# Replacing always-true separator waits with small dummy engine instructions on Vector and GpSimd, and trimming two implied waits in the attention phase

A Trainium2 kernel in raw Bass, reviewed for correctness before it was run.

## The reference

~~~python
import numpy as np
import jax
import jax.numpy as jnp
def _softmax(x, axis=-1):
    return jax.nn.softmax(x, axis=axis)
def _gelu(x):
    return jax.nn.gelu(x, approximate=True)
def _silu(x):
    return jax.nn.silu(x)
def _sigmoid(x):
    return jax.nn.sigmoid(x)
def _layernorm(x, axis=-1, eps=1e-05):
    m = jnp.mean(x, axis=axis, keepdims=True)
    v = jnp.var(x, axis=axis, keepdims=True)
    return (x - m) / jnp.sqrt(v + eps)
def _scatter_add(tgt, idx, src, axis=0):
    return tgt.at[idx].add(src)
def _segment_sum(src, seg, n):
    return jax.ops.segment_sum(src, seg, n)
kernel_name = 'mk_prb_d1_jaxref_r4_f7141c'
def setup_inputs(seed: int=0):
    np.random.seed(seed)
    _w = jnp.asarray
    def _L0_attn_setup():
        import jax, jax.numpy as jnp
        import numpy as np
        D_MODEL = 256
        STATE = 64
        HEADS = 8
        EXPAND = 2
        INNER = EXPAND * D_MODEL
        HEAD_DIM = INNER // HEADS
        PROJ_OUT = 2 * INNER + 2 * STATE + HEADS
        BATCH, SEQ = (2, 256)
        EPS = 1e-05
        def _layer_norm(x, gamma, beta):
            mu = jnp.mean(x, axis=-1, keepdims=True)
            xc = x - mu
            var = jnp.mean(xc * xc, axis=-1, keepdims=True)
            return xc * jax.lax.rsqrt(var + EPS) * gamma + beta
        def _mamba2(u, W_in, b_in, A_log, D_skip, dt_bias, W_out, b_out):
            B, L, _ = u.shape
            zxbcdt = u @ W_in + b_in
            z = zxbcdt[..., :INNER]
            xs = zxbcdt[..., INNER:2 * INNER].reshape(B, L, HEADS, HEAD_DIM)
            Bm = zxbcdt[..., 2 * INNER:2 * INNER + STATE]
            Cm = zxbcdt[..., 2 * INNER + STATE:2 * INNER + 2 * STATE]
            dt = jax.nn.softplus(zxbcdt[..., 2 * INNER + 2 * STATE:] + dt_bias)
            A = -jnp.exp(A_log)
            decay = jnp.exp(dt * A)
            dtx = dt[..., None] * xs
            def step(h, inp):
                dec_t, dtx_t, B_t, C_t = inp
                h = dec_t[:, :, None, None] * h + dtx_t[..., None] * B_t[:, None, None, :]
                y = jnp.einsum('bhpn,bn->bhp', h, C_t)
                return (h, y)
            h0 = jnp.zeros((B, HEADS, HEAD_DIM, STATE), u.dtype)
            scan_in = (jnp.moveaxis(decay, 1, 0), jnp.moveaxis(dtx, 1, 0), jnp.moveaxis(Bm, 1, 0), jnp.moveaxis(Cm, 1, 0))
            _, ys = jax.lax.scan(step, h0, scan_in)
            y = jnp.moveaxis(ys, 0, 1)
            y = y + D_skip[None, None, :, None] * xs
            y = y.reshape(B, L, INNER) * jax.nn.silu(z)
            return y @ W_out + b_out
        key = jax.random.key(seed)
        ks = jax.random.split(key, 6)
        g = lambda k, shape, sc: jax.random.normal(k, shape, jnp.float32) * sc
        return {'input_tensor': jax.random.normal(ks[0], (BATCH, SEQ, D_MODEL), jnp.float32), 'ln_gamma': jnp.ones((D_MODEL,), jnp.float32), 'ln_beta': jnp.zeros((D_MODEL,), jnp.float32), 'W_in': g(ks[1], (D_MODEL, PROJ_OUT), 0.02), 'b_in': jnp.zeros((PROJ_OUT,), jnp.float32), 'A_log': jnp.log(jnp.arange(1, HEADS + 1, dtype=jnp.float32)), 'D_skip': jnp.ones((HEADS,), jnp.float32), 'dt_bias': g(ks[2], (HEADS,), 0.1), 'W_out': g(ks[3], (INNER, D_MODEL), 0.02), 'b_out': jnp.zeros((D_MODEL,), jnp.float32)}
    _L0_attn_in = _L0_attn_setup()
    def _L0_ffn_setup():
        import jax, jax.numpy as jnp
        import numpy as np
        D_MODEL = 256
        N_HEAD = 16
        HEAD_DIM = D_MODEL // N_HEAD
        D_FF = 1024
        N_EXPERTS = 4
        EPS = 1e-05
        def _layer_norm(x, gamma, beta):
            mu = jnp.mean(x, axis=-1, keepdims=True)
            var = jnp.mean((x - mu) ** 2, axis=-1, keepdims=True)
            return (x - mu) / jnp.sqrt(var + EPS) * gamma + beta
        key = jax.random.key(seed)
        ks = jax.random.split(key, 20)
        f32 = jnp.float32
        sc = 1.0 / np.sqrt(D_MODEL)
        scf = 1.0 / np.sqrt(D_FF)
        return {'src': jax.random.normal(ks[0], (4, 128, D_MODEL), f32), 'Wq': jax.random.normal(ks[1], (D_MODEL, D_MODEL), f32) * sc, 'bq': jnp.zeros((D_MODEL,), f32), 'Wk': jax.random.normal(ks[2], (D_MODEL, D_MODEL), f32) * sc, 'bk': jnp.zeros((D_MODEL,), f32), 'Wv': jax.random.normal(ks[3], (D_MODEL, D_MODEL), f32) * sc, 'bv': jnp.zeros((D_MODEL,), f32), 'Wo': jax.random.normal(ks[4], (D_MODEL, D_MODEL), f32) * sc, 'bo': jnp.zeros((D_MODEL,), f32), 'router_w': jax.random.normal(ks[5], (D_MODEL, 1), f32) * 0.05, 'router_b': jnp.zeros((1,), f32), 'W1': jax.random.normal(ks[6], (N_EXPERTS, D_MODEL, D_FF), f32) * sc, 'b1': jnp.zeros((N_EXPERTS, D_FF), f32), 'W2': jax.random.normal(ks[7], (N_EXPERTS, D_FF, D_MODEL), f32) * scf, 'b2': jnp.zeros((N_EXPERTS, D_MODEL), f32), 'ln1_g': jnp.ones((D_MODEL,), f32), 'ln1_b': jnp.zeros((D_MODEL,), f32), 'ln2_g': jnp.ones((D_MODEL,), f32), 'ln2_b': jnp.zeros((D_MODEL,), f32)}
    _L0_ffn_in = _L0_ffn_setup()
    _d = {'L0_attn_input_tensor': _L0_attn_in['input_tensor'], 'L0_attn_ln_gamma': _L0_attn_in['ln_gamma'], 'L0_attn_ln_beta': _L0_attn_in['ln_beta'], 'L0_attn_W_in': _L0_attn_in['W_in'], 'L0_attn_b_in': _L0_attn_in['b_in'], 'L0_attn_A_log': _L0_attn_in['A_log'], 'L0_attn_D_skip': _L0_attn_in['D_skip'], 'L0_attn_dt_bias': _L0_attn_in['dt_bias'], 'L0_attn_W_out': _L0_attn_in['W_out'], 'L0_attn_b_out': _L0_attn_in['b_out'], 'L0_ffn_Wq': _L0_ffn_in['Wq'], 'L0_ffn_bq': _L0_ffn_in['bq'], 'L0_ffn_Wk': _L0_ffn_in['Wk'], 'L0_ffn_bk': _L0_ffn_in['bk'], 'L0_ffn_Wv': _L0_ffn_in['Wv'], 'L0_ffn_bv': _L0_ffn_in['bv'], 'L0_ffn_Wo': _L0_ffn_in['Wo'], 'L0_ffn_bo': _L0_ffn_in['bo'], 'L0_ffn_router_w': _L0_ffn_in['router_w'], 'L0_ffn_router_b': _L0_ffn_in['router_b'], 'L0_ffn_W1': _L0_ffn_in['W1'], 'L0_ffn_b1': _L0_ffn_in['b1'], 'L0_ffn_W2': _L0_ffn_in['W2'], 'L0_ffn_b2': _L0_ffn_in['b2'], 'L0_ffn_ln1_g': _L0_ffn_in['ln1_g'], 'L0_ffn_ln1_b': _L0_ffn_in['ln1_b'], 'L0_ffn_ln2_g': _L0_ffn_in['ln2_g'], 'L0_ffn_ln2_b': _L0_ffn_in['ln2_b']}
    _x0 = _d['L0_attn_input_tensor']
    _d['L0_attn_input_tensor'] = jax.random.normal(jax.random.fold_in(jax.random.key(seed), 1), (8, 512, 256), dtype=_x0.dtype)
    del _x0
    return _d
def reference(L0_attn_input_tensor, L0_attn_ln_gamma, L0_attn_ln_beta, L0_attn_W_in, L0_attn_b_in, L0_attn_A_log, L0_attn_D_skip, L0_attn_dt_bias, L0_attn_W_out, L0_attn_b_out, L0_ffn_Wq, L0_ffn_bq, L0_ffn_Wk, L0_ffn_bk, L0_ffn_Wv, L0_ffn_bv, L0_ffn_Wo, L0_ffn_bo, L0_ffn_router_w, L0_ffn_router_b, L0_ffn_W1, L0_ffn_b1, L0_ffn_W2, L0_ffn_b2, L0_ffn_ln1_g, L0_ffn_ln1_b, L0_ffn_ln2_g, L0_ffn_ln2_b):
    def _L0_attn_ref(input_tensor, ln_gamma, ln_beta, W_in, b_in, A_log, D_skip, dt_bias, W_out, b_out):
        import jax, jax.numpy as jnp
        import numpy as np
        D_MODEL = 256
        STATE = 64
        HEADS = 8
        EXPAND = 2
        INNER = EXPAND * D_MODEL
        HEAD_DIM = INNER // HEADS
        PROJ_OUT = 2 * INNER + 2 * STATE + HEADS
        BATCH, SEQ = (2, 256)
        EPS = 1e-05
        def _layer_norm(x, gamma, beta):
            mu = jnp.mean(x, axis=-1, keepdims=True)
            xc = x - mu
            var = jnp.mean(xc * xc, axis=-1, keepdims=True)
            return xc * jax.lax.rsqrt(var + EPS) * gamma + beta
        def _mamba2(u, W_in, b_in, A_log, D_skip, dt_bias, W_out, b_out):
            B, L, _ = u.shape
            zxbcdt = u @ W_in + b_in
            z = zxbcdt[..., :INNER]
            xs = zxbcdt[..., INNER:2 * INNER].reshape(B, L, HEADS, HEAD_DIM)
            Bm = zxbcdt[..., 2 * INNER:2 * INNER + STATE]
            Cm = zxbcdt[..., 2 * INNER + STATE:2 * INNER + 2 * STATE]
            dt = jax.nn.softplus(zxbcdt[..., 2 * INNER + 2 * STATE:] + dt_bias)
            A = -jnp.exp(A_log)
            decay = jnp.exp(dt * A)
            dtx = dt[..., None] * xs
            def step(h, inp):
                dec_t, dtx_t, B_t, C_t = inp
                h = dec_t[:, :, None, None] * h + dtx_t[..., None] * B_t[:, None, None, :]
                y = jnp.einsum('bhpn,bn->bhp', h, C_t)
                return (h, y)
            h0 = jnp.zeros((B, HEADS, HEAD_DIM, STATE), u.dtype)
            scan_in = (jnp.moveaxis(decay, 1, 0), jnp.moveaxis(dtx, 1, 0), jnp.moveaxis(Bm, 1, 0), jnp.moveaxis(Cm, 1, 0))
            _, ys = jax.lax.scan(step, h0, scan_in)
            y = jnp.moveaxis(ys, 0, 1)
            y = y + D_skip[None, None, :, None] * xs
            y = y.reshape(B, L, INNER) * jax.nn.silu(z)
            return y @ W_out + b_out
        normed = _layer_norm(input_tensor, ln_gamma, ln_beta)
        out = _mamba2(normed, W_in, b_in, A_log, D_skip, dt_bias, W_out, b_out)
        return input_tensor + out
    def _L0_ffn_ref(src, Wq, bq, Wk, bk, Wv, bv, Wo, bo, router_w, router_b, W1, b1, W2, b2, ln1_g, ln1_b, ln2_g, ln2_b):
        import jax, jax.numpy as jnp
        import numpy as np
        D_MODEL = 256
        N_HEAD = 16
        HEAD_DIM = D_MODEL // N_HEAD
        D_FF = 1024
        N_EXPERTS = 4
        EPS = 1e-05
        def _layer_norm(x, gamma, beta):
            mu = jnp.mean(x, axis=-1, keepdims=True)
            var = jnp.mean((x - mu) ** 2, axis=-1, keepdims=True)
            return (x - mu) / jnp.sqrt(var + EPS) * gamma + beta
        B, T, _ = src.shape
        q = (src @ Wq + bq).reshape(B, T, N_HEAD, HEAD_DIM)
        k = (src @ Wk + bk).reshape(B, T, N_HEAD, HEAD_DIM)
        v = (src @ Wv + bv).reshape(B, T, N_HEAD, HEAD_DIM)
        scale = HEAD_DIM ** (-0.5)
        scores = jnp.einsum('bqhd,bkhd->bhqk', q, k) * scale
        probs = jax.nn.softmax(scores, axis=-1)
        attn = jnp.einsum('bhqk,bkhd->bqhd', probs, v).reshape(B, T, D_MODEL)
        attn = attn @ Wo + bo
        x = _layer_norm(src + attn, ln1_g, ln1_b)
        keys = (x @ router_w + router_b)[..., 0]
        expert_idx = jnp.remainder(jnp.floor(keys).astype(jnp.int32), N_EXPERTS)
        ff_out = jnp.zeros_like(x)
        for e in range(N_EXPERTS):
            h = jax.nn.relu(x @ W1[e] + b1[e])
            y = h @ W2[e] + b2[e]
            ff_out = ff_out + jnp.where((expert_idx == e)[..., None], y, 0.0)
        return _layer_norm(x + ff_out, ln2_g, ln2_b)
    x = L0_attn_input_tensor
    xn = _layernorm(x, axis=-1)
    x = x + _L0_attn_ref(xn, L0_attn_ln_gamma, L0_attn_ln_beta, L0_attn_W_in, L0_attn_b_in, L0_attn_A_log, L0_attn_D_skip, L0_attn_dt_bias, L0_attn_W_out, L0_attn_b_out) + _L0_ffn_ref(xn, L0_ffn_Wq, L0_ffn_bq, L0_ffn_Wk, L0_ffn_bk, L0_ffn_Wv, L0_ffn_bv, L0_ffn_Wo, L0_ffn_bo, L0_ffn_router_w, L0_ffn_router_b, L0_ffn_W1, L0_ffn_b1, L0_ffn_W2, L0_ffn_b2, L0_ffn_ln1_g, L0_ffn_ln1_b, L0_ffn_ln2_g, L0_ffn_ln2_b)
    return x
_drawn_inputs = setup_inputs
def setup_inputs(seed=0):
    import zlib
    import numpy as np
    out = dict(_drawn_inputs(seed))
    spreads = {'L0_attn_ln_gamma': (1.0, 0.2),
     'L0_attn_ln_beta': (0.0, 0.1),
     'L0_attn_b_in': (0.0, 0.1),
     'L0_attn_D_skip': (1.0, 0.2),
     'L0_attn_b_out': (0.0, 0.1),
     'L0_ffn_bq': (0.0, 0.1),
     'L0_ffn_bk': (0.0, 0.1),
     'L0_ffn_bv': (0.0, 0.1),
     'L0_ffn_bo': (0.0, 0.1),
     'L0_ffn_b1': (0.0, 0.1),
     'L0_ffn_b2': (0.0, 0.1),
     'L0_ffn_ln1_g': (1.0, 0.2),
     'L0_ffn_ln1_b': (0.0, 0.1),
     'L0_ffn_ln2_g': (1.0, 0.2),
     'L0_ffn_ln2_b': (0.0, 0.1)}
    factors = {}
    for name, (base, spread) in spreads.items():
        noise = np.random.default_rng([zlib.crc32(name.encode()), seed]).standard_normal(out[name].shape)
        drawn = base * np.exp(spread * noise) if base else spread * noise
        out[name] = jnp.asarray(drawn.astype(out[name].dtype))
    for name, factor in factors.items():
        out[name] = (out[name] * factor).astype(out[name].dtype)
    return out
~~~

## The kernel before

This version passed the check below.

Parts that the change does not touch are left out, as marked.

~~~python
import concourse.bass as bass
from concourse import mybir
from contextlib import ExitStack
FP32 = mybir.dt.float32
BF16 = mybir.dt.bfloat16
I32 = mybir.dt.int32
U32 = mybir.dt.uint32
ALU = mybir.AluOpType
ACT = mybir.ActivationFunctionType
AX = mybir.AxisListType
P = 128
B, T, D = 8, 512, 256
NT = T // P
TILES = B * NT
KD = D // P
H, HD = 16, 16
UH = P // HD
PARTS = 3
PAIRS_Q = (0, 0, 1, 1, 0, 2)
PAIRS_K = (0, 1, 0, 1, 2, 0)
KS = len(PAIRS_Q) * HD
KM = KS + PARTS
SCALE = HD ** -0.5
INNER, STATE, HEADS, PW = 512, 64, 8, 64
PROJ = 2 * INNER + 2 * STATE + HEADS
JI = INNER // P
E, FF = 4, 1024
ETILES = TILES + E - 1
EPS = 1e-5
def wait(eng, sem, value):
    if not isinstance(value, int) or value > 0:
        eng.wait_ge(sem, value)
def apart(core, eng):
    eng.wait_ge(core.begun, 1)
class Steps:
    def __init__(self, eng, sem, base):
        self.eng, self.sem, self.at = eng, sem, base
    def then(self, ins, core=None):
        ins.then_inc(self.sem, 1)
        self.at = self.at + 1
        if core:
            apart(core, self.eng)
        self.eng.wait_ge(self.sem, self.at)
class Core:
    def __init__(self, nc, ctx, ins, out):
        self.nc, self.ctx, self.i, self.out = nc, ctx, ins, out
        self.psum = ctx.enter_context(nc.psum_tensor("psum", [P, 8, 512], FP32))
        self.bank = [self.psum[:, n] for n in range(8)]
        def dram(name, shape, dt=FP32):
            return nc.dram_tensor(name, shape, dt).ap()
        self.xn_dram = dram("xn_scratch", [B * T, D])
        self.nxT_dram = dram("nxT_scratch", [KD, P, B * T])
        self.parts_dram = dram("qk_parts", [2, B, 2, PARTS, P, T], BF16)
        self.rows_dram = dram("max_rows", [2, PARTS, UH * NT, P], BF16)
        self.v_dram = dram("v_scratch", [B * T, H * 2 * HD])
        self.x1_dram = dram("x1_scratch", [B * T, D])
        self.xg_dram = dram("x1_grouped", [ETILES * P, D])
        self.yg_dram = dram("y_grouped", [ETILES * P, D])
        self.r_dram = dram("other_branch", [B * T, D])
        self.begun = self.sem("begun")
        self.ident = self.sb("ident", [P, P])
        self.upper = self.sb("upper", [P, P])
        self.strict = self.sb("strict", [P, P])
        self.ones = self.sb("ones", [P, P])
        self.neg_half = self.sb("neg_half", [P, 8])
        self.dt_all = self.sb("dt_all", [P, TILES, HEADS])
        self.keys = self.sb("keys", [P, TILES])
        self.pos_i = self.sb("pos_i", [P, TILES], U32)
        self.which_i = self.sb("which_i", [P, ETILES], I32)
    def sb(self, name, shape, dt=FP32, ctx=None):
        return (ctx or self.ctx).enter_context(self.nc.sbuf_tensor(name, shape, dt))
    def sem(self, name, ctx=None):
        return (ctx or self.ctx).enter_context(self.nc.semaphore(name))
def row(vector):
    return vector.unsqueeze(0).to_broadcast([P, vector.shape[0]])
def constants(core):
    nc, c = core.nc, core
    with ExitStack() as ctx:
        filled = core.sem("filled", ctx)
        selected = core.sem("selected", ctx)
        zeroed = core.sem("zeroed", ctx)
# ... lines 82 to 86 left out
        @block.sync
        def _(sp):
            sp.wait_ge(zeroed, 1)
            for n in range(5):
                sp.dma_start(c.xg_dram.rearrange("(n t p) d -> n p t d", n=5, p=P)[n], zeros[:]).then_inc(zeroed, 16)
            sp.wait_ge(zeroed, 1 + 5 * 16)
        @block.gpsimd
        def _(pool):
            nc.gpsimd.memset(c.ident[:], 0.0)
            nc.gpsimd.memset(c.upper[:], 1.0)
            nc.gpsimd.memset(c.strict[:], 1.0)
            nc.gpsimd.memset(c.ones[:], 1.0)
            nc.gpsimd.memset(c.neg_half[:], -0.5).then_inc(filled, 1)
            pool.wait_ge(filled, 1)
            nc.gpsimd.affine_select(out=c.ident[:], in_=c.ident[:], compare_op=ALU.not_equal, fill=1.0,
                                    base=0, pattern=[[-1, P]], channel_multiplier=1).then_inc(selected, 1)
            nc.gpsimd.affine_select(out=c.upper[:], in_=c.upper[:], compare_op=ALU.is_ge, fill=0.0,
                                    base=0, pattern=[[1, P]], channel_multiplier=-1).then_inc(selected, 1)
            nc.gpsimd.affine_select(out=c.strict[:], in_=c.strict[:], compare_op=ALU.is_ge, fill=0.0,
                                    base=-1, pattern=[[-1, P]], channel_multiplier=1).then_inc(selected, 1)
            pool.wait_ge(selected, 3)
            nc.gpsimd.memset(c.neg_half[:], -0.5).then_inc(c.begun, 1)
            pool.wait_ge(c.begun, 1)
def project(core):
    nc, c, d = core.nc, core, core.i
    with ExitStack() as ctx:
        sb = lambda name, shape, dt=FP32: core.sb(name, shape, dt, ctx)
        sem = lambda name: core.sem(name, ctx)
        x = sb("x", [P, 2, NT, D])
        xn = sb("xn", [P, 2, NT, D])
        nx = sb("nx", [P, 2, NT, D])
        xnT = sb("xnT", [P, KD, T])
        nxT = sb("nxT", [P, 2, KD, T])
        wq, wk, wv = (sb(n, [P, KD, D]) for n in ("wq", "wk", "wv"))
        wdt = sb("wdt", [P, KD, HEADS])
        bq, bk, g_ln = (sb(n, [P, KD]) for n in ("bq", "bk", "g_ln"))
        bv = sb("bv", [P, D])
        full = sb("qk_full", [P, 4, T])
        rest = sb("qk_rest", [P, 4, T])
        parts = sb("qk_parts_sb", [P, 4, PARTS, T], BF16)
        v = sb("v_padded", [P, NT, H, 2 * HD])
        stats = sb("stats", [P, 2, NT, 6])
        mv = sb("mv", [P, 2, NT, 2])
        ve = sb("ve", [P, 2, NT])
# ... lines 131 to 159 left out
        WEIGHTS = 9 * 16
# ... lines 161 to 205 left out
        def _(dve):
            nc.vector.memset(v[:, :, :, HD:2 * HD], 1.0)
            dve.wait_ge(w_in, WEIGHTS - 16)
            STEPS = 6
# ... lines 210 to 212 left out
            def batch(b, i, p):
                step = Steps(dve, dve_step, STEPS * b)
                dve.wait_ge(x_in[p], 16 * (i + 1))
                for half, (src, dst) in enumerate(((x, xn), (xn, nx))):
# ... lines 217 to 231 left out
                    step.then(ins)
                    nc.vector.tensor_copy(ve[:, half, 0:1], ve[:, half, 0:1]).then_inc(xn_ready if half == 0 else nx_ready, 1)
            def rests(b):
                for j in range(4):
# ... lines 236 to 238 left out
                    dve.wait_ge(rest_ready, 8 * b + 2 * j + 1)
                    nc.vector.tensor_tensor(rest[:, j], full[:, j], parts[:, j, 0], ALU.subtract).then_inc(rest_ready, 1)
                    dve.wait_ge(rest_ready, 8 * b + 2 * j + 2)
                    nc.vector.tensor_copy(parts[:, j, 1], rest[:, j]).then_inc(mid_ready, 1)
# ... lines 243 to 261 left out
        def _(pool):
            def powers(b):
                for half in range(2):
                    pool.wait_ge(ln_var, 2 * b + half + 1)
                    nc.gpsimd.tensor_tensor(rstd[:, half], ve[:, half], c.neg_half[:, 0:NT], ALU.pow).then_inc(ln_rstd, 1)
            def lows(b):
                for j in range(4):
                    pool.wait_ge(mid_ready, 4 * b + j + 1)
                    nc.gpsimd.tensor_tensor(parts[:, j, 2], rest[:, j], parts[:, j, 1], ALU.subtract).then_inc(low_ready, 1)
            powers(0)
            with pool.Fori(0, B - 1) as b:
# ... lines 273 to 343 left out
JOBS = {1: ["OT3-"], 3: ["aT0-"], 4: ["aT1-", "neg1"], 5: ["OT0"], 7: ["Wo0-"], 8: ["Wo1-"], 9: ["OT1"],
        12: ["neg0+"], 13: ["OT2"]}
STEPS_B = 16
# ... lines 347 to 354 left out
def attend(core):
    nc, c, d = core.nc, core, core.i
    with ExitStack() as ctx:
        sb = lambda name, shape, dt=FP32: core.sb(name, shape, dt, ctx)
        sem = lambda name: core.sem(name, ctx)
        qs = sb("q_stack", [P, 4, UH, T], BF16)
        ks = sb("k_stack", [P, 4, UH, T], BF16)
        v = sb("v_tiles", [P, 2, NT, H * 2 * HD])
        probs = sb("probs", [P, 2, 4, T])
        nmax = sb("nmax", [P, 2, UH * NT])
        nrow = sb("nrow", [UH * NT, P])
        nrest = sb("nrest", [UH * NT, P])
        nparts = sb("nparts", [UH * NT, PARTS, P], BF16)
        oT = sb("oT", [P, 2, T])
        rsum = sb("rsum", [P, NT, 4])
# ... lines 370 to 390 left out
        rows_in = [sem(f"rows_in{n}") for n in range(2)]
        s1_ready = sem("s1_ready")
        max_done = sem("max_done")
        s2_ready = sem("s2_ready")
        exp_done = sem("exp_done")
        pv_done = sem("pv_done")
        oT_ready = sem("oT_ready")
        job_ready = sem("job_ready")
# ... lines 399 to 419 left out
        LOADS = 2 * len(PAIRS_Q) * 16
        last_ord = 10 * B
        @block.sync
        def _(sp):
            def stack(b, hf, p):
                for dst, pairs, n in ((qs, PAIRS_Q, 0), (ks, PAIRS_K, 1)):
                    for r, part in enumerate(pairs):
                        sp.dma_start(dst[HD * r:HD * r + HD, 2 * p + hf],
                                     c.parts_dram[n, b, hf, part].rearrange("(h e) t -> e h t", e=HD)
                                     ).then_inc(stack_in[2 * p + hf], 16)
            def rest(b, p):
                sp.dma_start(v[:, p], v_tiles[b]).then_inc(v_in[p], 16)
                sp.dma_start(xnb[:, p], xn_tiles[b]).then_inc(xn_in[p], 16)
            stack(0, 0, 0)
            sp.dma_start(wo[:], d["L0_ffn_Wo"].rearrange("(k p) n -> p k n", p=P)).then_inc(w_in, 16)
            for dst, name in ((bo, "bo"), (g1, "ln1_g"), (b1, "ln1_b")):
                sp.dma_start(dst[:], row(d["L0_ffn_" + name])).then_inc(w_in, 16)
            sp.dma_start(rw[:], row(d["L0_ffn_router_w"].rearrange("d o -> (d o)"))).then_inc(w_in, 16)
            with nc.allow_non_contiguous_dma(reason="one number"):
                sp.dma_start(rb[:], row(d["L0_ffn_router_b"])).then_inc(w_in, 16)
            stack(0, 1, 0)
            rest(0, 0)
            def body(b, p):
                wait(sp, s2_ready, 32 * b - 16)
                stack(b + 1, 0, 1 - p)
                wait(sp, s2_ready, 32 * b)
                stack(b + 1, 1, 1 - p)
                apart(core, sp)
                wait(sp, pv_done, 16 * b)
                wait(sp, res_done, 2 * b)
                rest(b + 1, 1 - p)
            body(0, 0)
            with sp.Fori(0, (B - 2) // 2) as i:
                body(2 * i + 1, 1)
                body(2 * i + 2, 0)
        @block.tensor
        def _(pe):
            pe.wait_ge(w_in, 6 * 16)
            def s1(b, hf, p, q, head):
                n = (2 * b + hf) * UH * NT + head * NT
                if head == 0:
                    pe.wait_ge(stack_in[2 * p + hf], LOADS * (q + 1))
                for t in range(NT):
                    wait(pe, max_done, n + t - 1)
                    nc.tensor.matmul(c.bank[t % 2], qs[0:KS, 2 * p + hf, head, bass.ts(t, P)],
                                     ks[0:KS, 2 * p + hf, head], start=True, stop=True).then_inc(s1_ready, 1)
            def s2(b, p, s):
                hf, g, k = s // 8, s // 4 % 2, s % 4
                if s % 8 == 0:
                    pe.wait_ge(rows_in[hf], 16 * (b + 1))
# ... lines 470 to 476 left out
            def pv(b, p, q, s):
# ... lines 478 to 483 left out
                for j in range(4):
                    ins = nc.tensor.matmul(c.bank[6][32 * j:32 * j + 32], v[:, p, k, bass.ts(s // 4 * 4 + j, 32)],
                                           probs[:, s % 2, j], start=k == 0, stop=k == 3)
                ins.then_inc(pv_done, 1)
            def job(name, n, b):
                wait(pe, job_taken, n)
                if name[:2] == "OT":
                    g = 4 * b + int(name[2]) - (4 if name[-1] == "-" else 0)
                    pe.wait_ge(oT_ready, g + 1)
                    for t in range(NT):
# ... lines 494 to 499 left out
                elif name[:2] == "Wo":
                    half = int(name[2])
                    pe.wait_ge(aT_ready, 2 * b)
                    for t in (2 * half, 2 * half + 1):
                        for k in range(KD):
                            ins = nc.tensor.matmul(c.bank[7][:, bass.ts(t % 2, D)], aT[:, k, bass.ts(t, P)], wo[:, k],
                                                   start=k == 0, stop=k == KD - 1)
                else:
                    hf = int(name[3])
                    u = 2 * b + 1 if hf else 2 * b + 2
                    pe.wait_ge(max_done, UH * NT * (u + 1))
                    ins = nc.tensor.transpose(c.bank[7][0:UH * NT, 0:P], nmax[:, hf], c.ident[:])
                ins.then_inc(job_ready, 1)
            for head in range(UH):
                s1(0, 0, 0, 0, head)
            job("neg0+", 0, -1)
            for head in range(4):
                s1(0, 1, 0, 0, head)
            def body(b, p, q, first=False, last=False):
                jobs = Jobs(b, first, last)
                for s in range(STEPS_B):
# ... lines 521 to 523 left out
                    elif not last:
                        w = s - 4
                        s1(b + 1, w // UH, 1 - p, q + p, w % UH)
                    if s == 0 and not first:
                        pv(b - 1, 1 - p, q - (1 - p), STEPS_B - 1)
# ... lines 529 to 543 left out
        def _(act):
            def job(name, n, b):
# ... lines 546 to 552 left out
                else:
                    u = 2 * b + 1 if name[3] == "1" else 2 * b + 2
                    wait(act, rows_made, u)
                    nc.scalar.copy(nrow[:], c.bank[7][0:UH * NT, 0:P]).then_inc(job_taken, 1)
            def out_copy(g, half):
                act.wait_ge(pv_done, 4 * (g + 1))
                wait(act, group_done, g - 1)
                nc.scalar.copy(oT[:, half], c.bank[6][:]).then_inc(oT_ready, 1)
            act.wait_ge(set_up, 2)
            job("neg0+", 0, -1)
            def body(b, first=False, last=False):
                jobs = Jobs(b, first, last)
                for s in range(STEPS_B):
                    wait(act, pv_done, 16 * b + s - 1)
                    for pair in range(2):
                        act.wait_ge(s2_ready, 2 * (16 * b + s) + pair + 1)
# ... lines 569 to 585 left out
        def _(dve):
            nc.vector.memset(junk[:], 0.0).then_inc(set_up, 1)
            dve.wait_ge(w_in, 6 * 16)
            def maxima(b, hf, head):
                n = (2 * b + hf) * UH * NT + head * NT
                for t in range(NT):
                    dve.wait_ge(s1_ready, n + t + 1)
                    nc.vector.tensor_reduce(nmax[:, hf, head * NT + t:head * NT + t + 1], c.bank[t % 2], axis=AX.X,
                                            op=ALU.max, negate=True).then_inc(max_done, 1)
            def group(name, n, b):
# ... lines 596 to 598 left out
                nc.vector.reciprocal(rsum[:], o[:, :, :, HD]).then_inc(recip_done, 1)
                dve.wait_ge(recip_done, 4 * b + g + 1 - (4 if name[-1] == "-" else 0))
                nc.vector.tensor_tensor(
                    attn[:, :, bass.ts(g, 4 * HD)].rearrange("p t (j e) -> p t j e", j=4),
                    o[:, :, :, 0:HD], rsum[:].unsqueeze(3).to_broadcast([P, NT, 4, HD]), ALU.mult).then_inc(job_taken, 1)
                dve.wait_ge(job_taken, n + 1)
                nc.vector.tensor_copy(junk[0:1, 0:1], junk[0:1, 0:1]).then_inc(group_done, 1)
# ... lines 606 to 616 left out
            def finish(b, s):
# ... lines 618 to 627 left out
                if s == 10:
                    dve.wait_ge(rstd_ready, b + 1)
                    wait(dve, x1_ready, 2 * b)
                    for t in range(NT):
                        ins = nc.vector.tensor_scalar(norm[:, t], res[:, t], mv[:, t, 0:1], rstd[:, t:t + 1],
                                                      ALU.subtract, ALU.mult)
                    ins.then_inc(norm_ready, 1)
                if s == 14:
                    dve.wait_ge(x1_ready, 2 * b + 2)
                    for t in range(NT):
                        ins = nc.vector.tensor_tensor_reduce(out=product[:, t], in0=x1[:, t], in1=rw[:], scale=1.0, scalar=0.0,
                                                             op0=ALU.mult, op1=ALU.add, accum_out=kt[:, t:t + 1])
                    step.at = 3 * b + 2
                    step.then(ins)
                    nc.vector.tensor_scalar(c.keys[:, bass.ts(b, NT)], kt[:], rb[:], None, ALU.add).then_inc(keys_done, 1)
            for head in range(UH):
                maxima(0, 0, head)
            for head in range(4):
                maxima(0, 1, head)
            def body(b, p, first=False, last=False):
                jobs = Jobs(b, first, last)
                for s in range(STEPS_B):
                    if s < 4:
                        maxima(b, 1, 4 + s)
                    elif not last:
                        maxima(b + 1, (s - 4) // UH, (s - 4) % UH)
                    for name, n in jobs.of[s]:
                        job(name, n, b, p)
# ... lines 656 to 658 left out
            with dve.Fori(0, (B - 2) // 2) as i:
                body(2 * i + 1, 1)
                body(2 * i + 2, 0)
            body(B - 1, 1, last=True)
            jobs = Jobs(B, tail=True)
            for s in range(STEPS_B):
                for name, n in jobs.of[s]:
                    job(name, n, B, 0)
                finish(B - 1, s)
            dve.wait_ge(keys_done, B)
        @block.gpsimd
        def _(pool):
            nc.gpsimd.memset(ks[KS:KM], 1.0).then_inc(set_up, 1)
            pool.wait_ge(w_in, 6 * 16)
            def rows(u, b, hf, p):
                step = Steps(pool, pool_step, 3 * u)
                ord_ = 0 if isinstance(b, int) and b == 0 and hf == 0 else (10 * b - 4 + (3 if hf else -2))
                if isinstance(b, int) and b == 0 and hf == 1:
                    ord_ = 1
                if isinstance(b, int) and b == 1 and hf == 0:
                    ord_ = 4
                apart(core, pool)
                pool.wait_ge(job_taken, ord_ + 1)
                wait(pool, rows_in[hf], 16 * b)
                step.then(nc.gpsimd.tensor_copy(nparts[:, 0], nrow[:]))
                step.then(nc.gpsimd.tensor_tensor(nrest[:], nrow[:], nparts[:, 0], ALU.subtract), core)
                step.then(nc.gpsimd.tensor_copy(nparts[:, 1], nrest[:]))
                nc.gpsimd.tensor_tensor(nparts[:, 2], nrest[:], nparts[:, 1], ALU.subtract).then_inc(rows_made, 1)
                apart(core, pool)
                pool.wait_ge(rows_made, u + 1)
                pool.wait_ge(s1_ready, UH * NT * (u + 1))
                pool.dma_start(c.rows_dram[hf].rearrange("a r q -> r a q"), nparts[:]).then_inc(rows_out, 16)
                apart(core, pool)
                pool.wait_ge(rows_out, 16 * (u + 1))
                pool.dma_start(qs[KS:KM, 2 * p + hf].rearrange("a h t -> a (h t)"),
                               c.rows_dram[hf].rearrange("a r q -> a (r q)")).then_inc(rows_in[hf], 16)
            def add_bias(b, p, q):
                pool.wait_ge(xn_in[p], 16 * (q + 1))
                nc.gpsimd.tensor_tensor(xnb[:, p], xnb[:, p], bo[:].unsqueeze(1).to_broadcast([P, NT, D]),
                                        ALU.add).then_inc(xnb_ready, 1)
            def finish(b):
                pool.wait_ge(ve_ready, b + 1)
                nc.gpsimd.tensor_tensor(rstd[:], ve[:], c.neg_half[:, 0:NT], ALU.pow).then_inc(rstd_ready, 1)
                pool.wait_ge(norm_ready, b + 1)
                wait(pool, x1_out, 16 * b)
                wait(pool, keys_done, b)
                nc.gpsimd.tensor_tensor(x1[:], norm[:], g1[:].unsqueeze(1).to_broadcast([P, NT, D]), ALU.mult).then_inc(x1_ready, 1)
                pool.wait_ge(x1_ready, 2 * b + 1)
                nc.gpsimd.tensor_tensor(x1[:], x1[:], b1[:].unsqueeze(1).to_broadcast([P, NT, D]), ALU.add).then_inc(x1_ready, 1)
                apart(core, pool)
                pool.wait_ge(x1_ready, 2 * b + 2)
                pool.dma_start(x1_tiles[b], x1[:]).then_inc(x1_out, 16)
            rows(0, 0, 0, 0)
            def body(b, p, q, first=False, last=False):
                rows(2 * b + 1, b, 1, p)
                add_bias(b, p, q)
                if not first:
                    finish(b - 1)
                if not last:
                    rows(2 * b + 2, b + 1, 0, 1 - p)
            body(0, 0, 0, first=True)
            with pool.Fori(0, (B - 2) // 2) as i:
                body(2 * i + 1, 1, i)
                body(2 * i + 2, 0, i + 1)
            body(B - 1, 1, B // 2 - 1, last=True)
            finish(B - 1)
            pool.wait_ge(x1_out, 16 * B)
def route(core):
    nc, c = core.nc, core
    with ExitStack() as ctx:
        sb = lambda name, shape, dt=FP32: core.sb(name, shape, dt, ctx)
        sem = lambda name: core.sem(name, ctx)
        whole = sb("whole", [P, TILES], I32)
# ... lines 732 to 734 left out
        run = sb("run", [P, 2, E, TILES])
        at = sb("at", [P, E, TILES])
        caps = sb("caps", [P, E])
        caps_i = sb("caps_i", [P, E], I32)
# ... lines 739 to 757 left out
        def _(dve):
# ... lines 759 to 761 left out
            step.then(nc.vector.tensor_tensor(above[:], fl[:], c.keys[:], ALU.is_gt))
            step.then(nc.vector.tensor_tensor(fl[:], fl[:], above[:], ALU.subtract))
            step.then(nc.vector.tensor_copy(whole[:], fl[:]))
            step.then(nc.vector.tensor_scalar(whole[:], whole[:], E - 1, None, ALU.bitwise_and))
# ... lines 766 to 784 left out
            for e in range(1, E):
                step.then(nc.vector.tensor_tensor(start[:, e:e + 1], start[:, e - 1:e], caps[:, e - 1:e], ALU.add))
            step.then(nc.vector.tensor_tensor(run[:, 1 - a], run[:, a], totals, ALU.subtract))
            step.then(nc.vector.tensor_tensor(at[:], within, run[:, 1 - a], ALU.add))
            step.then(nc.vector.tensor_tensor(at[:], at[:], start[:].unsqueeze(2).to_broadcast([P, E, TILES]), ALU.add))
            step.then(nc.vector.tensor_tensor(at[:], at[:], one_hot[:], ALU.mult))
            step.then(nc.vector.tensor_reduce(pos[:], at[:].rearrange("p e t -> p t e"), axis=AX.X, op=ALU.add))
            step.then(nc.vector.tensor_scalar(pos[:], pos[:], -1.0, None, ALU.add))
            nc.vector.tensor_copy(c.pos_i[:], pos[:]).then_inc(pos_ready, 1)
# ... lines 794 to 800 left out
        @block.tensor
        def _(pe):
            pe.wait_ge(hot, 1)
            nc.tensor.matmul(c.bank[0][:, 0:E * TILES], c.upper[:], one_hot[:].rearrange("p e t -> p (e t)"), start=True, stop=True)
            nc.tensor.matmul(c.bank[1][:, 0:E * TILES], c.ones[:], one_hot[:].rearrange("p e t -> p (e t)"), start=True,
                             stop=True).then_inc(counted, 1)
        @block.sync
        def _(sp):
            def load(b, p):
                sp.dma_start(x1[:, p], x1_tiles[b]).then_inc(x1_in[p], 16)
            load(0, 0)
            load(1, 1)
            with sp.Fori(0, B // 2 - 1) as i:
                for p in range(2):
                    sp.wait_ge(scattered[p], 16 * NT * (i + 1))
                    load(2 * i + 2 + p, p)
        @block.gpsimd
        def _(pool):
            nc.gpsimd.iota(first_i[:], pattern=[[P, ETILES]], base=0, channel_multiplier=0).then_inc(iota_done, 1)
            pool.wait_ge(pos_ready, 1)
            def scatter(b, i, p):
                apart(core, pool)
                if p == 0:
                    wait(pool, scattered[1], 16 * NT * i)
                else:
                    pool.wait_ge(scattered[0], 16 * NT * (i + 1))
                nc.gpsimd.tensor_copy(idx[:], c.pos_i[:, bass.ts(b, NT)]).then_inc(idx_done, 1)
                apart(core, pool)
                pool.wait_ge(idx_done, b + 1)
                pool.wait_ge(x1_in[p], 16 * (i + 1))
                for t in range(NT):
                    pool.indirect_dma_start(c.xg_dram, bass.IndirectOffsetOnAxis(ap=idx[:, t:t + 1], axis=0),
                                            x1[:, p, t], None).then_inc(scattered[p], 16)
            scatter(0, 0, 0)
            scatter(1, 0, 1)
            with pool.Fori(1, B // 2) as i:
                for p in range(2):
                    scatter(2 * i + p, i, p)
            for p in range(2):
                pool.wait_ge(scattered[p], 16 * NT * B // 2)
def experts(core):
    nc, c, d = core.nc, core, core.i
    with ExitStack() as ctx:
        sb = lambda name, shape, dt=FP32: core.sb(name, shape, dt, ctx)
        sem = lambda name: core.sem(name, ctx)
        NH, KF = FF // 512, FF // P
        w1 = sb("w1", [P, E, KD, FF])
        w2 = sb("w2", [P, E, KF, D])
        b1 = sb("b1e", [P, E, FF])
        b2 = sb("b2e", [P, E, D])
        g2, be2 = sb("g2", [P, D]), sb("be2", [P, D])
        xg = sb("xg", [P, 4, D])
# ... lines 853 to 873 left out
        LAST = ETILES - 1
        UN = 4
        def loop(eng, body):
            for i in range(UN):
                body(i, i, 0)
            with eng.Fori(1, (ETILES - 3) // UN) as j:
                for n in range(UN):
                    body(UN * j + n, n, j)
# ... lines 882 to 966 left out
        def _(dve):
# ... lines 968 to 975 left out
            def tail(i, n):
# ... lines 977 to 987 left out
                wait(dve, y_r, 2 * i - 2)
                step.then(nc.vector.tensor_scalar(norm[:, n % 2], res[:], mv[:, 0:1], rstd[:], ALU.subtract, ALU.mult))
            bias(0)
            def body(i, n, j):
# ... lines 992 to 996 left out
        def _(pool):
            pool.wait_ge(w_in, 16 * 18)
            def body(i, n, j):
                pool.wait_ge(ve_r, i + 1)
                nc.gpsimd.tensor_tensor(rstd[:], ve[:], c.neg_half[:, 0:1], ALU.pow).then_inc(rstd_r, 1)
                pool.wait_ge(dve_step, 4 * i + 4)
                wait(pool, y_out[n % 2], 16 * (2 * j + n // 2))
                nc.gpsimd.tensor_tensor(y[:, n % 2], norm[:, n % 2], g2[:], ALU.mult).then_inc(y_r, 1)
                pool.wait_ge(y_r, 2 * i + 1)
                nc.gpsimd.tensor_tensor(y[:, n % 2], y[:, n % 2], be2[:], ALU.add).then_inc(y_r, 1)
            loop(pool, body)
def collect(core):
    nc, c = core.nc, core
    with ExitStack() as ctx:
        sb = lambda name, shape, dt=FP32: core.sb(name, shape, dt, ctx)
        sem = lambda name: core.sem(name, ctx)
        y = sb("y_c", [P, 2, NT, D])
        r = sb("r_c", [P, 2, NT, D])
        o = sb("o_c", [P, 2, NT, D])
        idx = sb("idx_c", [P, 2, NT], U32)
        gathered = [sem("gathered0"), sem("gathered1")]
        r_in = [sem("r_in0"), sem("r_in1")]
        idx_done, added = sem("idx_done_c"), sem("added")
        out_done = [sem("out_done0"), sem("out_done1")]
        block = ctx.enter_context(nc.Block())
        r_tiles = c.r_dram.rearrange("(b t p) d -> b p t d", t=NT, p=P)
        out_tiles = c.out.rearrange("b (t p) d -> b p t d", p=P)
        def loop(eng, body):
            for b in range(2):
                body(b, b, 0)
            with eng.Fori(1, B // 2) as i:
                for p in range(2):
                    body(2 * i + p, p, i)
        @block.gpsimd
        def _(pool):
            def body(b, p, i):
                apart(core, pool)
                wait(pool, gathered[p], 16 * NT * i)
                wait(pool, added, b - 1)
                nc.gpsimd.tensor_copy(idx[:, p], c.pos_i[:, bass.ts(b, NT)]).then_inc(idx_done, 1)
                apart(core, pool)
                pool.wait_ge(idx_done, b + 1)
                for t in range(NT):
                    pool.indirect_dma_start(y[:, p, t], None, c.yg_dram,
                                            bass.IndirectOffsetOnAxis(ap=idx[:, p, t:t + 1], axis=0)).then_inc(gathered[p], 16)
            loop(pool, body)
        @block.vector
        def _(dve):
            def body(b, p, i):
                dve.wait_ge(gathered[p], 16 * NT * (i + 1))
                dve.wait_ge(r_in[p], 16 * (i + 1))
                wait(dve, out_done[p], 16 * i)
                nc.vector.tensor_tensor(o[:, p], y[:, p], r[:, p], ALU.add).then_inc(added, 1)
            loop(dve, body)
        @block.scalar
        def _(act):
            def body(b, p, i):
                act.wait_ge(added, b + 1)
                act.dma_start(out_tiles[b], o[:, p]).then_inc(out_done[p], 16)
            loop(act, body)
            for p in range(2):
                act.wait_ge(out_done[p], 16 * B // 2)
        @block.sync
        def _(sp):
# ... lines 1061 to 1064 left out
def mamba(core):
    nc, c, d = core.nc, core, core.i
    with ExitStack() as ctx:
# ... lines 1068 to 1093 left out
        BT = sb("BT", [STATE, P])
        CT = sb("CT", [P, 2, P])
# ... lines 1096 to 1098 left out
        L = sb("L", [P, 2, HEADS, P])
        E2 = sb("E2", [P, 2, JI, P])
        Gm = sb("Gm", [P, P])
        M = sb("M", [P, 2, HEADS, P])
        CE = sb("CE", [P, 2, JI, P])
# ... lines 1104 to 1107 left out
        HB = sb("HB", [P, JI, P])
# ... lines 1109 to 1122 left out
        W_LOADS = 17
        x_t = d["L0_attn_input_tensor"].rearrange("b (t p) d -> (b t) p d", p=P)
        xn_t = c.xn_dram.rearrange("(i p) d -> i p d", p=P)
        r_t = c.r_dram.rearrange("(i p) d -> i p d", p=P)
        def chunks(eng, body):
            for n in range(NT):
                body(n, 0, n)
# ... lines 1130 to 1311 left out
        def _(dve):
# ... lines 1313 to 1345 left out
            v.tensor_tensor(a_all[:], c.dt_all[:], a_row[:].unsqueeze(1).to_broadcast([P, TILES, HEADS]),
                            ALU.mult).then_inc(set_done, 1)
            H0 = step.at
            def front_a(i, n):
# ... lines 1350 to 1361 left out
                v.tensor_tensor(dtx[:, p], xs[:].rearrange("p (h e) -> p h e", h=HEADS),
                                c.dt_all[:, bass.ds(i, 1)].rearrange("p o h -> p (o h)").unsqueeze(2).to_broadcast([P, HEADS, PW]),
                                ALU.mult).then_inc(dtx_r, 1)
            def front_b(i, n):
                p = n % 2
                dve.wait_ge(g_mm, i + 1)
                v.tensor_tensor(Gm[:], c.bank[1][:, 3 * P:4 * P], c.upper[:], ALU.mult).then_inc(Gm_r, 1)
                dve.wait_ge(Gm_r, i + 1)
                dve.wait_ge(L_r, i + 1)
                v.tensor_tensor(M[:, p], L[:, p], Gm[:].unsqueeze(1).to_broadcast([P, HEADS, P]), ALU.mult).then_inc(M_r, 1)
                dve.wait_ge(E_r, i + 1)
                v.tensor_tensor(CE[:, p], E2[:, p], CT[:, p].unsqueeze(1).to_broadcast([P, JI, P]), ALU.mult).then_inc(CE_r, 1)
                dve.wait_ge(th_r, i + 1)
                v.scalar_tensor_tensor(out=gate[:, p], in0=th[:], scalar=1.0, in1=z[:], op0=ALU.add,
                                       op1=ALU.mult).then_inc(gate_r, 1)
            st_before = 0
            front_a(0, 0)
            front_b(0, 0)
            def body(i, b, n):
# ... lines 1381 to 1387 left out
                wait(dve, out_mm, i)
                v.tensor_tensor(yg[:], c.bank[7].rearrange("p (j t) -> p j t", t=P), gate[:, n % 2], ALU.mult).then_inc(yg_r, 1)
                if n < NT - 1:
                    own = c.bank[3][:, 0:JI * PW].rearrange("p (j e) -> p j e", j=JI)
# ... lines 1392 to 1395 left out
                    else:
                        v.tensor_tensor(Hs[:], Hs[:], E2[:, n % 2, :, P - 1:P].to_broadcast([P, JI, PW]),
                                        ALU.mult).then_inc(h_step, 1)
                        dve.wait_ge(h_step, H0 + 2 * b + n)
                        v.tensor_tensor(Hs[:], Hs[:], own, ALU.add).then_inc(h_r, 1)
# ... lines 1401 to 1408 left out
        def _(pool):
            pool.wait_ge(set_done, 1)
            g = nc.gpsimd
            def front(i, b, n):
                p = n % 2
                wait(pool, e_mm, i - 1)
                g.tensor_tensor(aU[:, p], c.upper[:].unsqueeze(1).to_broadcast([P, HEADS, P]),
                                a_all[:, bass.ds(i, 1)].rearrange("p o h -> p (o h)").unsqueeze(2).to_broadcast([P, HEADS, P]),
                                ALU.mult).then_inc(aU_r, 1)
                pool.wait_ge(xs_r, i + 1)
                wait(pool, y_mm, i - 1)
                g.tensor_tensor(xsD[:, p], xs[:].rearrange("p (h e) -> p h e", h=HEADS),
                                d_row[:].unsqueeze(2).to_broadcast([P, HEADS, PW]), ALU.mult).then_inc(xsD_r, 1)
                pool.wait_ge(dtx_r, i + 1)
                pool.wait_ge(L_r, i + 1)
                g.tensor_tensor(wdtx[:, p], dtx[:, p], L[:, p, :, P - 1:P].to_broadcast([P, HEADS, PW]), ALU.mult).then_inc(wdtx_r, 1)
                pool.wait_ge(xr_in[p], 32 * (2 * b + n // 2 + 1))
                wait(pool, r_r, i - 1)
# ... lines 1427 to 1444 left out
_INS = ['L0_attn_input_tensor', 'L0_attn_ln_gamma', 'L0_attn_ln_beta', 'L0_attn_W_in', 'L0_attn_b_in',
# ... lines 1446 to 1449 left out
def kernel(**inputs):
# ... lines 1451 to 1455 left out
    for name in _INS:
        a = np.ascontiguousarray(inputs[name])
        arrays["in_" + name] = a
        ins[name] = nc.dram_tensor("in_" + name, a.shape, mybir.dt.from_np(a.dtype), kind="ExternalInput").ap()
    out = nc.dram_tensor("out_0", (B, T, D), FP32, kind="ExternalOutput").ap()
# ... lines 1461 to 1464 left out
~~~

## The change

The change drops the `begun` semaphore and the `apart` waits on it. In their place `settle` issues a one-element instruction on the engine itself, after the real wait and before the dependent instruction or DMA. It removes two waits that other waits already imply: `pv_done` on the sync queue and `s1_ready` on GpSimd. The two GpSimd copies that split the negated row maxima into bf16 parts become multiplications by `c.ones`, so that sequence uses `tensor_tensor` only.

~~~diff
--- before.py
+++ after.py
@@ -29,19 +29,22 @@
 EPS = 1e-5
 def wait(eng, sem, value):
     if not isinstance(value, int) or value > 0:
         eng.wait_ge(sem, value)
-def apart(core, eng):
-    eng.wait_ge(core.begun, 1)
+def settle(core, eng):
+    if eng is core.nc.vector:
+        eng.memset(core.pad_dve[:], 0.0)
+    else:
+        eng.tensor_tensor(core.pad_pool[:], core.ones[0:1, 0:1], core.ones[0:1, 0:1], ALU.mult)
 class Steps:
     def __init__(self, eng, sem, base):
         self.eng, self.sem, self.at = eng, sem, base
     def then(self, ins, core=None):
         ins.then_inc(self.sem, 1)
         self.at = self.at + 1
+        self.eng.wait_ge(self.sem, self.at)
         if core:
-            apart(core, self.eng)
-        self.eng.wait_ge(self.sem, self.at)
+            settle(core, core.nc.vector)
 class Core:
     def __init__(self, nc, ctx, ins, out):
         self.nc, self.ctx, self.i, self.out = nc, ctx, ins, out
         self.psum = ctx.enter_context(nc.psum_tensor("psum", [P, 8, 512], FP32))
@@ -56,9 +59,10 @@
         self.x1_dram = dram("x1_scratch", [B * T, D])
         self.xg_dram = dram("x1_grouped", [ETILES * P, D])
         self.yg_dram = dram("y_grouped", [ETILES * P, D])
         self.r_dram = dram("other_branch", [B * T, D])
-        self.begun = self.sem("begun")
+        self.pad_dve = self.sb("pad_dve", [1, 1])
+        self.pad_pool = self.sb("pad_pool", [1, 1])
         self.ident = self.sb("ident", [P, P])
         self.upper = self.sb("upper", [P, P])
         self.strict = self.sb("strict", [P, P])
         self.ones = self.sb("ones", [P, P])
@@ -104,10 +108,8 @@
                                     base=0, pattern=[[1, P]], channel_multiplier=-1).then_inc(selected, 1)
             nc.gpsimd.affine_select(out=c.strict[:], in_=c.strict[:], compare_op=ALU.is_ge, fill=0.0,
                                     base=-1, pattern=[[-1, P]], channel_multiplier=1).then_inc(selected, 1)
             pool.wait_ge(selected, 3)
-            nc.gpsimd.memset(c.neg_half[:], -0.5).then_inc(c.begun, 1)
-            pool.wait_ge(c.begun, 1)
 def project(core):
     nc, c, d = core.nc, core, core.i
     with ExitStack() as ctx:
         sb = lambda name, shape, dt=FP32: core.sb(name, shape, dt, ctx)
@@ -443,10 +445,8 @@
                 wait(sp, s2_ready, 32 * b - 16)
                 stack(b + 1, 0, 1 - p)
                 wait(sp, s2_ready, 32 * b)
                 stack(b + 1, 1, 1 - p)
-                apart(core, sp)
-                wait(sp, pv_done, 16 * b)
                 wait(sp, res_done, 2 * b)
                 rest(b + 1, 1 - p)
             body(0, 0)
             with sp.Fori(0, (B - 2) // 2) as i:
@@ -676,21 +676,19 @@
                 if isinstance(b, int) and b == 0 and hf == 1:
                     ord_ = 1
                 if isinstance(b, int) and b == 1 and hf == 0:
                     ord_ = 4
-                apart(core, pool)
                 pool.wait_ge(job_taken, ord_ + 1)
                 wait(pool, rows_in[hf], 16 * b)
-                step.then(nc.gpsimd.tensor_copy(nparts[:, 0], nrow[:]))
-                step.then(nc.gpsimd.tensor_tensor(nrest[:], nrow[:], nparts[:, 0], ALU.subtract), core)
-                step.then(nc.gpsimd.tensor_copy(nparts[:, 1], nrest[:]))
+                step.then(nc.gpsimd.tensor_tensor(nparts[:, 0], nrow[:], c.ones[0:UH * NT], ALU.mult))
+                step.then(nc.gpsimd.tensor_tensor(nrest[:], nrow[:], nparts[:, 0], ALU.subtract))
+                step.then(nc.gpsimd.tensor_tensor(nparts[:, 1], nrest[:], c.ones[0:UH * NT], ALU.mult))
                 nc.gpsimd.tensor_tensor(nparts[:, 2], nrest[:], nparts[:, 1], ALU.subtract).then_inc(rows_made, 1)
-                apart(core, pool)
                 pool.wait_ge(rows_made, u + 1)
-                pool.wait_ge(s1_ready, UH * NT * (u + 1))
+                settle(core, nc.gpsimd)
                 pool.dma_start(c.rows_dram[hf].rearrange("a r q -> r a q"), nparts[:]).then_inc(rows_out, 16)
-                apart(core, pool)
                 pool.wait_ge(rows_out, 16 * (u + 1))
+                settle(core, nc.gpsimd)
                 pool.dma_start(qs[KS:KM, 2 * p + hf].rearrange("a h t -> a (h t)"),
                                c.rows_dram[hf].rearrange("a r q -> a (r q)")).then_inc(rows_in[hf], 16)
             def add_bias(b, p, q):
                 pool.wait_ge(xn_in[p], 16 * (q + 1))
@@ -704,10 +702,10 @@
                 wait(pool, keys_done, b)
                 nc.gpsimd.tensor_tensor(x1[:], norm[:], g1[:].unsqueeze(1).to_broadcast([P, NT, D]), ALU.mult).then_inc(x1_ready, 1)
                 pool.wait_ge(x1_ready, 2 * b + 1)
                 nc.gpsimd.tensor_tensor(x1[:], x1[:], b1[:].unsqueeze(1).to_broadcast([P, NT, D]), ALU.add).then_inc(x1_ready, 1)
-                apart(core, pool)
                 pool.wait_ge(x1_ready, 2 * b + 2)
+                settle(core, nc.gpsimd)
                 pool.dma_start(x1_tiles[b], x1[:]).then_inc(x1_out, 16)
             rows(0, 0, 0, 0)
             def body(b, p, q, first=False, last=False):
                 rows(2 * b + 1, b, 1, p)
@@ -818,17 +816,17 @@
         def _(pool):
             nc.gpsimd.iota(first_i[:], pattern=[[P, ETILES]], base=0, channel_multiplier=0).then_inc(iota_done, 1)
             pool.wait_ge(pos_ready, 1)
             def scatter(b, i, p):
-                apart(core, pool)
                 if p == 0:
                     wait(pool, scattered[1], 16 * NT * i)
                 else:
                     pool.wait_ge(scattered[0], 16 * NT * (i + 1))
+                settle(core, nc.gpsimd)
                 nc.gpsimd.tensor_copy(idx[:], c.pos_i[:, bass.ts(b, NT)]).then_inc(idx_done, 1)
-                apart(core, pool)
                 pool.wait_ge(idx_done, b + 1)
                 pool.wait_ge(x1_in[p], 16 * (i + 1))
+                settle(core, nc.gpsimd)
                 for t in range(NT):
                     pool.indirect_dma_start(c.xg_dram, bass.IndirectOffsetOnAxis(ap=idx[:, t:t + 1], axis=0),
                                             x1[:, p, t], None).then_inc(scattered[p], 16)
             scatter(0, 0, 0)
@@ -1029,14 +1027,14 @@
                     body(2 * i + p, p, i)
         @block.gpsimd
         def _(pool):
             def body(b, p, i):
-                apart(core, pool)
                 wait(pool, gathered[p], 16 * NT * i)
                 wait(pool, added, b - 1)
+                settle(core, nc.gpsimd)
                 nc.gpsimd.tensor_copy(idx[:, p], c.pos_i[:, bass.ts(b, NT)]).then_inc(idx_done, 1)
-                apart(core, pool)
                 pool.wait_ge(idx_done, b + 1)
+                settle(core, nc.gpsimd)
                 for t in range(NT):
                     pool.indirect_dma_start(y[:, p, t], None, c.yg_dram,
                                             bass.IndirectOffsetOnAxis(ap=idx[:, p, t:t + 1], axis=0)).then_inc(gathered[p], 16)
             loop(pool, body)
~~~

## The check

The check is the build for the chip, then a run in the instruction-level simulator with its race detector on. The run must end, and the outputs must be finite and agree with the reference within bounds. The ways it can end:

A. it passes
B. a data race: two accesses to the same memory (SBUF, PSUM or DRAM) that nothing orders, a PSUM bank conflict among them
C. a semaphore race: a wait that different increments can meet, or an increment or clear that is not ordered with a wait and can change what the wait sees
D. deadlock or hang: instructions wait on each other for ever, whether the build finds the cycle, the simulator stops, or the run times out
E. NaN or inf turns up in an output or on the way
F. wrong values: finite, but they differ from the reference by more than the check allows
G. a read of memory that was never written or still holds another tile's data, or an access out of bounds
H. the build refuses the kernel: no space, an operand or instruction that the hardware rules do not allow, or a check of the builder such as low-precision accumulation
I. the chip stops the program with an error

## The review, before the run

**Removed `pv_done` wait (sync, `attend`).** `rest(b + 1, 1 - p)` overwrites `v[:, 1-p]` and `xnb[:, 1-p]`, last used by batch b-1. What remains is `wait(sp, res_done, 2 * b)`.
- The residual of batch b-1 needs its `Wo0-` and `Wo1-` jobs, at s = 7 and 8 of body b.
- On TensorE these follow every `pv` of batch b-1, including step 15, which runs at s = 0 of body b.
- `OT3-` also needs `oT_ready` up to 4b, and `out_copy` gives that only after `pv_done >= 16b`.

So `res_done >= 2b` carries the reads of `v` with it. For b = 0 both waits were skipped and buffer 1 is fresh. Safe.

**Removed `s1_ready` wait (GpSimd, `rows`).** The second DMA writes `qs[KS:KM, 2p+hf]`, partitions 96 to 98, which `s2` of batch b-2 read.
- `pool.wait_ge(job_taken, ord_ + 1)` follows ScalarE's copy into `nrow`, which follows a TensorE transpose behind `max_done >= 32(u+1)`.
- That transpose is later in TensorE's stream than `s2` of batch b-2, and later than every `s1` of unit u.
- Jobs are serialised by `wait(pe, job_taken, n)`, so no other increment can stand in.

Reuse of `rows_dram[hf]` is still held by `wait(pool, rows_in[hf], 16 * b)`. TensorE's own `rows_in` wait for the previous batch precedes the next `neg` job. Safe.

**Counts.** `rows` still calls `step.then` three times for `Steps(pool, pool_step, 3 * u)`. `rows_made` gains 1 and `rows_out` 16 per unit. `settle` increments nothing, so no later threshold moves, and it adds no wait that could block. No visible use of `begun` or `apart` remains.

**Order in `Steps.then`.** The wait now comes first and the dummy second. Before each new `pad_dve` write, Vector waits on an instruction issued after the previous one. These writes are ordered.

**`pad_pool`, the place of least trust.** Nothing reads it, but it is written repeatedly.
- In `rows`, the settle before the first DMA and the settle after `rows_out` are separated only by a DMA's semaphore.
- In `collect`, body(0)'s second settle and body(1)'s first have no effective wait between them. `gathered[1]` and `added` both have threshold 0.

This is a write after a write, from one engine, one instruction form and one partition. The same Q7 core therefore handles both. The GPSIMD page of the Trainium skill warns about a Pool instruction reading partitions that a *different* core wrote, which is not this case. The dummy reads `c.ones`, not its pad, so there is no same-engine read after write. A detector that demands a semaphore for any same-engine overlap would still object. `product[:, t]`, a scratch output with one slot per t, weakly hints that the author has avoided such overlaps before.

**Engine test.** `eng is core.nc.vector` relies on the attribute returning the same object each time. If it did not, Vector would write `pad_pool` as well.

**Constants.** `c.ones` is set before the `filled` increment. GpSimd waits on that, and the block ends after `selected` reaches 3. The deleted second memset of `neg_half` only repeated the first. Safe.

**Shapes and dtypes.** `c.ones[0:UH * NT]` is [32, 128], matching `nrow` and `nparts[:, 0]`. Mixed fp32/bf16 `tensor_tensor` already existed in `nparts[:, 2]`. All inputs start at partition 0.

**Numerics.** Multiplying by 1.0 is exact before the bf16 rounding, and the remainders are taken from the stored part. The three-part split is unchanged.

**Space.** Two [1, 1] tensors cost a few bytes per partition.

**Scatter and gather indices.** `idx` is still overwritten only after the `scattered` or `gathered`/`added` waits, and the DMAs still follow `idx_done`. Safe.

Chances: A 57%, B 31%, C 3%, D 1%, E 1%, F 2%, G 1%, H 3%, I 1%.

Forecast: A

## The result

The version failed with a data race.

~~~text
RaceCondition: Single-core race (core 0)
WRITE(pad_pool) without proper synchronization with prior op WRITE(pad_pool) which is Pool instruction #68, but this WRITE is only synchronized with Pool instructions through #67.
Prior Instruction I-5526 :  PL TensorTensor wait:S[rows_made]>=1 out=[dt.float32@pad_pool_set:[[1, 1], [1, 1]]] in=[dt.float32@ones_set:[[128, 1], [1, 1]], dt.float32@ones_set:[[128, 1], [1, 1]]] op=AluOpType.mult 
Current Instruction I-5529 :  PL TensorTensor wait:S[rows_out]>=16 out=[dt.float32@pad_pool_set:[[1, 1], [1, 1]]] in=[dt.float32@ones_set:[[128, 1], [1, 1]], dt.float32@ones_set:[[128, 1], [1, 1]]] op=AluOpType.mult 
~~~

## The repair

A later version passed the same check. Against the failing version:

~~~diff
--- before.py
+++ after.py
@@ -25,22 +25,24 @@
 PROJ = 2 * INNER + 2 * STATE + HEADS
 JI = INNER // P
 E, FF = 4, 1024
 ETILES = TILES + E - 1
 EPS = 1e-5
 def wait(eng, sem, value):
     if not isinstance(value, int) or value > 0:
         eng.wait_ge(sem, value)
 def settle(core, eng):
+    cell = core.pad[:, core.pads:core.pads + 1]
+    core.pads += 1
     if eng is core.nc.vector:
-        eng.memset(core.pad_dve[:], 0.0)
+        eng.memset(cell, 0.0)
     else:
-        eng.tensor_tensor(core.pad_pool[:], core.ones[0:1, 0:1], core.ones[0:1, 0:1], ALU.mult)
+        eng.tensor_tensor(cell, core.ones[0:1, 0:1], core.ones[0:1, 0:1], ALU.mult)
 class Steps:
     def __init__(self, eng, sem, base):
         self.eng, self.sem, self.at = eng, sem, base
     def then(self, ins, core=None):
         ins.then_inc(self.sem, 1)
         self.at = self.at + 1
         self.eng.wait_ge(self.sem, self.at)
         if core:
             settle(core, core.nc.vector)
@@ -54,20 +56,19 @@
         self.xn_dram = dram("xn_scratch", [B * T, D])
         self.nxT_dram = dram("nxT_scratch", [KD, P, B * T])
         self.parts_dram = dram("qk_parts", [2, B, 2, PARTS, P, T], BF16)
         self.rows_dram = dram("max_rows", [2, PARTS, UH * NT, P], BF16)
         self.v_dram = dram("v_scratch", [B * T, H * 2 * HD])
         self.x1_dram = dram("x1_scratch", [B * T, D])
         self.xg_dram = dram("x1_grouped", [ETILES * P, D])
         self.yg_dram = dram("y_grouped", [ETILES * P, D])
         self.r_dram = dram("other_branch", [B * T, D])
-        self.pad_dve = self.sb("pad_dve", [1, 1])
-        self.pad_pool = self.sb("pad_pool", [1, 1])
+        self.pad, self.pads = self.sb("pad", [1, 128]), 0
         self.ident = self.sb("ident", [P, P])
         self.upper = self.sb("upper", [P, P])
         self.strict = self.sb("strict", [P, P])
         self.ones = self.sb("ones", [P, P])
         self.neg_half = self.sb("neg_half", [P, 8])
         self.dt_all = self.sb("dt_all", [P, TILES, HEADS])
         self.keys = self.sb("keys", [P, TILES])
         self.pos_i = self.sb("pos_i", [P, TILES], U32)
         self.which_i = self.sb("which_i", [P, ETILES], I32)
~~~

## Why

**The fault.** `settle` on GpSimd always writes the same cell:

`eng.tensor_tensor(core.pad_pool[:], core.ones[0:1, 0:1], core.ones[0:1, 0:1], ALU.mult)`

The instruction carries no `then_inc`, so no wait can name its completion. With no drain between two such writes, a later GpSimd compute instruction has to increment a semaphore, and GpSimd has to wait on it, directly or through another engine, before the second write.

**The pair in the message.** Both instructions come from `rows(0, 0, 0, 0)`. With u = 0, `pool.wait_ge(rows_made, u + 1)` gives the `rows_made` threshold 1, and `pool.wait_ge(rows_out, 16 * (u + 1))` gives the `rows_out` threshold 16. The order of events is:

1. The `nparts[:, 2]` subtraction increments `rows_made`.
2. The first `settle` waits for `rows_made >= 1` and writes `pad_pool`. This is Pool instruction #68.
3. The store to `c.rows_dram[hf]` is issued and increments `rows_out` by 16.
4. The second `settle` waits for `rows_out >= 16` and writes `pad_pool` again.

When the store is issued, the latest GpSimd completion established by a wait is that of step 1. The DMA's semaphore reports the DMA, not the dummy issued ahead of it. Step 4 is therefore "only synchronized with Pool instructions through #67", which fits #67 being the `nparts[:, 2]` subtraction.

**Other pairs of the same kind** (not run, since the tool stopped at the first):

- In `scatter`, the second `settle` of one call and the first of the next have only indirect DMAs and their `scattered` wait between them.
- In `collect`, the second `settle` of one `body` and the first of the next have only DMAs and waits between them.

**The repair.** These lines give each traced call its own cell of a [1, 128] tensor:

`cell = core.pad[:, core.pads:core.pads + 1]`
`core.pads += 1`

The two writes of the message now go to different bytes. A `Fori` body is traced once, so its cell is written again on every trip. On GpSimd in the code shown, an incrementing instruction that is waited on lies between the two writes:

- In `rows`, the `step.then` calls and `rows_made` do this.
- In `finish`, `x1_ready` does this.
- In `scatter` and `collect`, `idx_done` does this.

The visible GpSimd calls number 16 in `rows`, 4 in `finish`, 8 in `scatter` and 8 in `collect`. That makes 36, which fits in 128.

This is a cure, not a silencing. The unordered overlap of the message is gone and no check was relaxed. The memset branch now takes its own cells of the same tensor too; no message concerns Vector.

The repair leaves alone the removed `pv_done` and `s1_ready` waits, the multiplications by `c.ones` and the dropped second `neg_half` memset. They passed in the later version and have nothing to do with the failure.

**Not settled.** The evidence does not show why the separators are needed, nor whether `pad_dve` would have raised its own report.

## On a chip

No harm is visible; as far as the evidence goes, the objection is the checker's alone. Both writes store 1.0 times 1.0 and no line shown reads the cell. By the Trainium skill's GPSIMD page, partition 0 belongs to one Q7 core, which starts the next instruction after finishing its share of the last; no chip run is shown.

## The review in hindsight

The review found the exact pair: "the settle before the first DMA and the settle after `rows_out` are separated only by a DMA's semaphore". It named `pad_pool` as the place of least trust, then chose A with B at 31%.

The sentence "The same Q7 core therefore handles both." agrees with the skill page; the step that went wrong is resting the forecast on it. It argues about harm on the chip, while the check runs a race detector. The review itself added that a detector demanding a semaphore "would still object" and left the point open.

It already held the right test. For `pad_dve` it accepted the order because "Vector waits on an instruction issued after the previous one". Applied to `pad_pool`, that test fails: `settle` has no `then_inc`, and between the two calls in `rows` there are only a `dma_start` and the wait on its semaphore. The earlier version shows such an order, for example in `constants`. Its second write of `neg_half` by GpSimd comes only after `pool.wait_ge(filled, 1)`, the semaphore that the first one increments.

In `collect` it stressed thresholds of 0. The wait's value is not the point, since a DMA wait that really blocks leaves the pair just as unordered. The same pattern between consecutive `scatter` calls went unmentioned.

The work on the two removed waits and on the numerics stood.

## What to carry to other kernels

Treat a dummy or padding instruction as a real write: ask which increment, on it or on a later compute instruction of its own engine, that engine waits on, directly or through another engine, or which drain of that engine comes, before the same bytes are written again. A DMA's completion semaphore does not vouch for a compute instruction that was merely issued ahead of that DMA and signals nothing. When the question is whether this race detector accepts a kernel, two GpSimd writes of the same bytes in program order still need such a waited-on increment or a drain between them, even if they store the same value and nobody reads it. With one scratch cell per traced call, as in the repair, still check that each loop has such a waited-on increment or a drain between two writes of the same cell.
